# A change to a kernel

A Trainium2 kernel in raw Bass. Each change is traced through the code before it is run; then its result is given, and at the end why.

## The inputs

From the reference program:

~~~python
kernel_name = 'mk_gnn_preln_d1_gnn_r32_480b9d'
_drawn_inputs = setup_inputs
def setup_inputs(seed: int=0):
    np.random.seed(seed)
    _w = jnp.asarray
    def _rec_inputs():
        import jax
        import jax.numpy as jnp
        _gk = jax.random.key(seed)
        x = -0.000202 + 1 * jax.random.normal(jax.random.fold_in(_gk, 1), (50000, 128), jnp.float32)
        src = jax.random.randint(jax.random.fold_in(_gk, 2), (50000,), 0, 50000, jnp.int32)
        dst = jax.random.randint(jax.random.fold_in(_gk, 3), (50000,), 0, 50000, jnp.int32)
        _o = jnp.argsort(dst, stable=True)
        src = src[_o]
        dst = dst[_o]
        edge_type_32 = jax.random.randint(jax.random.fold_in(_gk, 12), (50000,), 0, 32, jnp.int32)
        edge_weight1 = jax.random.uniform(jax.random.fold_in(_gk, 13), (50000, 1), jnp.float32, 0.0, 0.999998)
        return (x, src, dst, edge_type_32, edge_weight1)
    x, src, dst, edge_type_32, edge_weight1 = _rec_inputs()
    def _L0_gnn_setup():
        import jax, jax.numpy as jnp
        import numpy as np
        N, E, D, F, R, B = (50000, 50000, 128, 128, 32, 8)
        key = jax.random.key(seed)
        ks = jax.random.split(key, 9)
        h = jax.random.normal(ks[0], (N, D), dtype=jnp.float32)
        src = jax.random.randint(ks[1], (E,), 0, N, dtype=jnp.int32)
        dst = jax.random.randint(ks[2], (E,), 0, N, dtype=jnp.int32)
        etype = jax.random.randint(ks[3], (E,), 0, R, dtype=jnp.int32)
        norm = jax.random.uniform(ks[4], (E, 1), dtype=jnp.float32)
        weight = jax.random.normal(ks[5], (B, D, F), dtype=jnp.float32) * (2.0 / (D + F)) ** 0.5
        w_comp = jax.random.normal(ks[6], (R, B), dtype=jnp.float32) * (2.0 / (R + B)) ** 0.5
        loop_weight = jax.random.normal(ks[7], (D, F), dtype=jnp.float32) * (2.0 / (D + F)) ** 0.5
        h_bias = jnp.zeros((F,), dtype=jnp.float32)
        return {'h': h, 'src': src, 'dst': dst, 'etype': etype, 'norm': norm, 'weight': weight, 'w_comp': w_comp, 'loop_weight': loop_weight, 'h_bias': h_bias}
    _L0_gnn_all = _L0_gnn_setup()
    _L0_gnn_in = {k: v for k, v in _L0_gnn_all.items() if k in ('weight', 'w_comp', 'loop_weight', 'h_bias')}
    del _L0_gnn_all
    return {'x': x, 'src': src, 'dst': dst, 'edge_type_32': edge_type_32, 'edge_weight1': edge_weight1, 'L0_gnn_weight': _L0_gnn_in['weight'], 'L0_gnn_w_comp': _L0_gnn_in['w_comp'], 'L0_gnn_loop_weight': _L0_gnn_in['loop_weight'], 'L0_gnn_h_bias': _L0_gnn_in['h_bias']}
def setup_inputs(seed=0):
    import zlib
    import numpy as np
    out = dict(_drawn_inputs(seed))
    spreads = {'L0_gnn_h_bias': (0.0, 0.1)}
    factors = {}
    for name, (base, spread) in spreads.items():
        noise = np.random.default_rng([zlib.crc32(name.encode()), seed]).standard_normal(out[name].shape)
        drawn = base * np.exp(spread * noise) if base else spread * noise
        out[name] = jnp.asarray(drawn.astype(out[name].dtype))
    for name, factor in factors.items():
        out[name] = (out[name] * factor).astype(out[name].dtype)
    return out
~~~

## The kernel

This version passes the check below. Parts that the changes do not touch are left out, as marked.

~~~python
from contextlib import ExitStack
import numpy as np
import concourse.bass as bass
from concourse import mybir
ALU = mybir.AluOpType
ACT = mybir.ActivationFunctionType
F32 = mybir.dt.float32
BF16 = mybir.dt.bfloat16
F16 = mybir.dt.float16
I32 = mybir.dt.int32
AX_X = mybir.AxisListType.X
P = 128
G = 4
# ... lines 14 to 25 stand in the diff
PREP_STEPS = 14
PICK_STEP = PREP + EARLY * PREP_STEPS
# ... lines 28 to 33 stand in the diff
    for g in range(first, count):
        step(g, g // ring, g % ring)
def hold(eng, passed):
# ... lines 37 to 43 left out
def is_before(g, n):
    return isinstance(g, int) and g < n
def tiles_of(edges):
# ... lines 47 to 53 stand in the diff
    EP = NT * P
    B = weight.shape[0]
    R = mix_weight.shape[0] // G
    F = loop_weight.shape[1]
# ... lines 58 to 74 stand in the diff
    with ctx:
        def sb(name, shape, dt=F32):
            return ctx.enter_context(nc.sbuf_tensor(name, shape, dt))
        def psum(name, shape, dt=F32):
            return ctx.enter_context(nc.psum_tensor(name, shape, dt))
        def sem(name):
            return ctx.enter_context(nc.semaphore(name))
        iota_i = sb("iota_i", [P, P], I32)
        part_i = sb("part_i", [P, 1], I32)
        iota_n = sb("iota_n", [P, P])
        part_f = sb("part_f", [P, 1])
# ... lines 86 to 90 left out
        win_i = sb("win_i", [P, BINS], I32)
        win_off = sb("win_off", [P, BINS])
        w_all = sb("w_all", [P, B, F])
        w_loop = sb("w_loop", [P, F])
        w_mix = sb("w_mix", [P, G * B])
        src_all = sb("src_all", [P, NT], I32)
        type_bc = sb("type_bc", [P, 2, TYPES, P], I32)
        kind_i = sb("kind_i", [P, 1], I32)
        kind_f = sb("kind_f", [P, 1])
        norm_all = sb("norm_all", [P, NT])
        dst_i = sb("dst_i", [P, NT], I32)
        dst_f = sb("dst_f", [P, NT])
# ... lines 103 to 109 stand in the diff
        signs = sb("signs", [P, SPAN, NT], BF16)
        below_sum = sb("below_sum", [P, SPAN])
        in_bin = sb("in_bin", [P, SPAN])
        bin_n = sb("bin_n", [P, BINS])
        bin_count = sb("bin_count", [P, SPAN, BINS], F16)
        bad16 = sb("bad16", [P, 1], F16)
        ones16 = sb("ones16", [P, 1], F16)
        falls = sb("falls", [P, NT])
        bad = sb("bad", [P, 4])
        hist = sb("hist", [1, BINS + 1])
        ones_row = sb("ones_row", [1, BINS])
        upto = sb("upto", [1, BINS])
# ... lines 122 to 128 stand in the diff
        mode_i = sb("mode_i", [1, 1], I32)
        xg = sb("xg", [P, RING, G, D])
        stats = sb("stats", [P, RING, DV, 6])
# ... lines 132 to 137 left out
        idx = sb("idx", [P, RING, G], I32)
# ... lines 139 to 142 left out
        z = sb("z", [P, RING, 3, F])
        u = sb("u", [P, RING, F])
        sum_a = sb("sum_a", [P, RING, F])
        sum_b = sb("sum_b", [P, RING, F])
        msg = sb("msg", [P, RING, G, C])
        xw = sb("xw", [P, LRING, G, D])
        nstats = sb("nstats", [P, NRING, G, 6])
        nmv = sb("nmv", [P, NRING, G, 2])
        nstd = sb("nstd", [P, NRING, G])
        nrstd = sb("nrstd", [P, NRING, G])
# ... lines 153 to 161 stand in the diff
        ccur = sb("ccur", [P, C])
        cdst = sb("cdst", [P, P])
        ceq = sb("ceq", [P, P])
        cwork = sb("cwork", [P, P])
        cc = sb("cc", [P, 8])
        cidx = sb("cidx", [P, 1], I32)
        y_ps = [psum(f"y_ps{r}", [P, B, F]) for r in range(RING)]
        hT_ps = psum("hT_ps", [P, G, P])
        mix_ps = psum("mix_ps", [P, 512])
        free_first, free_next = (NT - 3) % RING, (NT - 2) % RING
        win_ps = [y_ps[free_first][:, 0:G, :], y_ps[free_first][:, G:2 * G, :],
                  y_ps[free_next][:, 0:G, :], y_ps[free_next][:, G:2 * G, :]]
        hwT_ps = [hT_ps[:, :, :], mix_ps[:, :].rearrange("p (t e) -> p t e", t=G)]
        s_iotas = sem("s_iotas")
        passed = {e: sem(f"passed_{e}") for e in ("sp", "pool", "dve")}
        s_step = sem("s_step")
# ... lines 178 to 184 left out
        s_weights = sem("s_weights")
        s_loop = sem("s_loop")
        s_share = sem("s_share")
# ... lines 188 to 193 stand in the diff
        s_start = sem("s_start")
        s_table = sem("s_table")
        s_idx = sem("s_idx")
# ... lines 197 to 205 left out
        s_mix = sem("s_mix")
        s_relu = sem("s_relu")
        s_mix_ps = sem("s_mix_ps")
# ... lines 209 to 219 left out
        s_stored = [sem(f"s_stored{q}") for q in range(RING)]
        c_zero = sem("c_zero")
        c_zero_st = sem("c_zero_st")
        c_load = sem("c_load")
# ... lines 224 to 230 left out
        c_own = sem("c_own")
# ... lines 232 to 235 left out
        n_x = [sem(f"n_x{q}") for q in range(LRING)]
        n_seg = [sem(f"n_seg{q}") for q in range(LRING)]
# ... lines 238 to 250 left out
        X_WIN = x[0:(NW - 1) * P, :].rearrange("(w p) d -> p w d", p=P)
        OUT_WIN = out[0:(NW - 1) * P, :].rearrange("(w p) d -> p w d", p=P)
        LAST_FULL = NW - 1 - (NGW - 1) * G
        block = ctx.enter_context(nc.Block())
        @block.sync
        def _(sp):
            def load_types(c):
                if c >= 2:
                    sp.wait_ge(s_hot, (c - 1) * TYPES)
                groups = min(TYPES, NG - c * TYPES)
                for j in range(G):
                    sp.dma_start(type_bc[R * j:R * j + R, c % 2, 0:groups, :],
                                 type_rows[j:j + 1, c * TYPES:c * TYPES + groups, :].to_broadcast([R, groups, P])
                                 ).then_inc(s_types[c % 2], 16)
            sp.dma_start(src_all[:, 0:FIRST], src[:, 0:FIRST]).then_inc(s_src_first, 16)
            sp.dma_start(src_all[:, FIRST:NT], src[:, FIRST:NT]).then_inc(s_src, 16)
# ... lines 267 to 276 stand in the diff
                if g == 1:
# ... lines 278 to 297 stand in the diff
                if g == MODE_STORE:
# ... lines 299 to 306 stand in the diff
            sp.wait_ge(s_table, 16)
            compact = sp.value_load(mode, min_val=0, max_val=1)
# ... lines 309 to 320 stand in the diff
                for q in range(LRING):
                    sp.wait_ge(n_seg[q], 16 * G)
                    load_windows(q, q, row_tab, c_reload)
            def store_results(g, q, full=G, last=0):
                r = q % NRING
                sp.wait_ge(n_res, g + 1)
                if full:
                    sp.dma_start(OUT_WIN[:, bass.ds(g * G, full), :], res[:, r, 0:full, :]).then_inc(n_out[r], 16)
                if last:
                    sp.dma_start(out[(NW - 1) * P:N, :], res[0:last, r, full, :]).then_inc(n_out[r], 16)
            def reload_windows(g, n, q, full=G, last=0):
                store_results(g - LRING, q)
                load_windows(g, q, row_tab, n_seg[q], full, last)
            sweep(sp, NGW - 1, reload_windows, LRING, LRING, LRING)
            last_g = NGW - 1
            reload_windows(last_g, last_g // LRING, last_g % LRING, LAST_FULL, LAST)
            for g in range(NGW - LRING, last_g):
                store_results(g, g % NRING)
            store_results(last_g, last_g % NRING, LAST_FULL, LAST)
            for r in range(NRING):
                sp.wait_ge(n_out[r], 16 * (len(range(r, NGW, NRING)) + (r == last_g % NRING and LAST_FULL > 0)))
        @block.gpsimd
        def _(pool):
            nc.gpsimd.iota(iota_i[:, :], [[1, P]], base=0, channel_multiplier=0).then_inc(s_iotas, 1)
            nc.gpsimd.iota(part_i[:, :], [[0, 1]], base=0, channel_multiplier=1).then_inc(s_iotas, 1)
            nc.gpsimd.iota(win_i[:, :], [[P, BINS]], base=0, channel_multiplier=0).then_inc(s_iotas, 1)
            pool.wait_ge(s_src_first, 16)
            def add_pair(t, r):
                pool.wait_ge(s_z, t + 1)
                nc.gpsimd.tensor_tensor(u[:, r, :], z[:, r, 0, :], z[:, r, 1, :], ALU.add).then_inc(s_u, 1)
            def dst_column(g, n, q):
                if not is_before(g, RING):
                    pool.wait_ge(s_stored[q], n * 16)
                nc.gpsimd.tensor_copy(msg[:, q, :, F:C], dst_c[:, bass.ds(g * G, G)].unsqueeze(2)).then_inc(s_dst_col, 1)
            def gains(g, q):
# ... lines 356 to 359 left out
                    pool.wait_ge(s_mix, g - (RING - 1))
                nc.gpsimd.tensor_tensor(gain[:, q, :], norm_all[:, bass.ds(g * G, G)], rstd[:, q, :],
                                        ALU.mult).then_inc(s_gain, 1)
# ... lines 363 to 370 stand in the diff
                for w in range(EARLY):
                    if g == PREP + w * PREP_STEPS - 4:
                        ask_x(w)
                    if g == PICK_STEP - 7 + w:
                        pool.wait_ge(n_seg[w], 16 * G)
                        relative(w, 0, w, n_rel)
            def gathers(g, n, q):
                if not beyond(g, NG):
# ... lines 379 to 382 left out
                    nc.gpsimd.tensor_copy(idx[:, q, :], src_all[:, bass.ds(g * G, G)]).then_inc(s_idx, 1)
# ... lines 384 to 388 left out
                for j in range(G):
                    if g == 2 and j == G - 1:
                        add_pair(0, 0)
                    if not beyond(g, NG):
                        nc.gpsimd.indirect_dma_start(
                            xg[:, q, j, :], None, x, bass.IndirectOffsetOnAxis(ap=idx[:, q, j:j + 1], axis=0)
# ... lines 395 to 406 left out
            sweep(pool, NG, gathers)
            gathers(NG, NG // RING, NG % RING)
            for g in range(EARLY, EARLY + 2):
                ask_x(g)
            gathers(NG + 1, (NG + 1) // RING, (NG + 1) % RING)
            for g in range(EARLY + 2, LRING):
                ask_x(g)
            pool.wait_ge(s_table, 16)
            compact = pool.value_load(mode, min_val=0, max_val=1)
# ... lines 416 to 422 stand in the diff
                    nc.gpsimd.indirect_dma_start(
                        ccur[:, :], None, msgs, bass.IndirectOffsetOnAxis(ap=cidx[:, :], axis=0)).then_inc(c_cur, 16)
                    pool.wait_ge(c_new, t + 1)
                    hold(pool, passed["pool"])
                    nc.gpsimd.indirect_dma_start(
                        msgs, bass.IndirectOffsetOnAxis(ap=cidx[:, :], axis=0), ccur[:, :], None).then_inc(c_st, 16)
                    pool.wait_ge(c_st, t * 16 + 16)
                pool.wait_ge(c_reload, LRING * G * 16)
                pool.wait_ge(n_pick, PICKED)
                for g in range(EARLY):
                    relative(g, 0, g, c_rel)
                pool.wait_ge(c_pick, PICKED)
            def load_x(g, n, q, full=G, last=0):
                pool.wait_ge(n_res, g - LRING + 1)
                if full:
                    pool.dma_start(xw[:, q, 0:full, :], X_WIN[:, bass.ds(g * G, full), :]).then_inc(n_x[q], 16)
                if last:
                    pool.dma_start(xw[0:last, q, full, :], x[(NW - 1) * P:N, :]).then_inc(n_x[q], 16)
                window_relative(g - LAG, round_before(n, q, LAG, LRING), (q - LAG) % LRING)
            LAG = 3
            def window_relative(g, n, q, windows=G):
                pool.wait_ge(n_seg[q], n * (16 * G) + 16 * windows)
                if not is_before(g, NRING):
                    pool.wait_ge(n_pick, g - (NRING - 1))
                relative(g, n, q, n_rel, windows)
# ... lines 448 to 457 left out
        def _(act):
# ... lines 459 to 485 left out
            def window_std(g, q):
                r = q % NRING
                act.wait_ge(n_mv, g + 1)
                nc.scalar.activation(nstd[:, r, :], nmv[:, r, :, 1], ACT.Sqrt, bias=eps_col[:, 0:1]).then_inc(n_std, 1)
# ... lines 490 to 493 left out
            def window_hT(g, q):
# ... lines 495 to 498 left out
                nc.scalar.activation(hwT[:, r, :, :], hwT_ps[q % 2], ACT.Copy).then_inc(n_hT_sb, 1)
# ... lines 500 to 510 left out
            def step(g, n, q):
# ... lines 512 to 514 left out
                def normalised(tiles):
                    for j in tiles:
                        nc.scalar.activation(h[:, q, j, :], xg[:, q, j, :], ACT.Relu,
                                             bias=neg_mean[:, q, j:j + 1]).then_inc(s_relu, 1)
# ... lines 519 to 542 left out
            act.dma_start(dst_i[:, :], dst).then_inc(s_dst, 16)
            act.dma_start(next_i[:, :], dst_next).then_inc(s_dst, 16)
            act.dma_start(w_mix[:, :], mix_weight).then_inc(s_weights, 16)
            act.dma_start(w_all[:, :, :], weight.rearrange("b d f -> d b f")).then_inc(s_weights, 16)
# ... lines 547 to 578 left out
        def _(pe):
            def count_bins(half):
                counts = y_ps[RING - 1][0:1, 0:B // 2, :].rearrange("p b f -> p (b f)")
# ... lines 582 to 589 left out
            def products(g, q, j):
# ... lines 591 to 598 left out
                elif j == RING - 1:
# ... lines 600 to 602 left out
            def step(g, n, q):
# ... lines 604 to 608 left out
                messages(0)
                messages(1)
                messages(2)
# ... lines 612 to 617 stand in the diff
                    count_bins(0)
                pe.wait_ge(s_relu, g * G + G)
                for j in range(G):
                    mm = nc.tensor.transpose(hT_ps[:, j, :], h[:, q, j, :], ident[:, :])
                mm.then_inc(s_hT, 1)
                messages(3)
            step(0, 0, 0)
            count_bins(1)
            sweep(pe, NG - 1, step, first=1)
            step(NG - 1, (NG - 1) // RING, (NG - 1) % RING)
            def window_transposes(g, q):
                pe.wait_ge(n_h, g + 1)
                for j in range(G):
                    mm = nc.tensor.transpose(hwT_ps[q % 2][:, j, :], hw[:, q % NRING, j, :], ident[:, :])
                mm.then_inc(n_hT, 1)
            pe.wait_ge(s_table, 16)
            compact = pe.value_load(mode, min_val=0, max_val=1)
            pe.wait_ge(s_hT_sb, NG)
            window_transposes(0, 0)
            products(NG - 1, (NG - 1) % RING, 0)
            products(NG - 1, (NG - 1) % RING, 1)
            pe.wait_ge(s_mix, NG)
            window_transposes(1, 1)
            products(NG - 1, (NG - 1) % RING, 2)
            products(NG - 1, (NG - 1) % RING, 3)
            with pe.If(compact > 0):
                pe.wait_ge(n_hT_sb, 2)
                with pe.Fori(0, NT) as t:
# ... lines 646 to 648 left out
                    nc.tensor.matmul(mix_ps[:, 0:F], ceq[:, :], cm[:, 0:F], start=True, stop=True).then_inc(c_sum, 1)
                pe.wait_ge(c_pick, PICKED)
            def window_sums(g, q, windows=G):
                r = q % NRING
                pe.wait_ge(n_hT_sb, g + 1)
                pe.wait_ge(n_pick, g + 1)
                if not is_before(g, NRING):
                    pe.wait_ge(n_res, g - (NRING - 1))
# ... lines 657 to 668 stand in the diff
                window_transposes(g, q)
                window_sums(g - 1, (q - 1) % LRING)
            pe.wait_ge(s_loop, 16 * 3)
            window_sums(0, 0)
            sweep(pe, NGW, node_step, LRING, LRING, 2)
            g = NGW - 1
            window_sums(g, g % LRING, LAST_FULL + 1)
        @block.vector
        def _(dve):
            nc.vector.memset(ones[:, :], 1.0)
            nc.vector.memset(eps_col[:, :], EPS).then_inc(s_consts, 1)
            nc.vector.memset(ones16[:, :], 1.0)
            nc.vector.memset(ones_row[:, :], 1.0)
            dve.wait_ge(s_iotas, 3)
            nc.vector.tensor_copy(iota_n[:, :], iota_i[:, :])
            nc.vector.tensor_copy(part_f[:, :], part_i[:, :])
            nc.vector.tensor_copy(win_off[:, :], win_i[:, :])
            nc.vector.tensor_scalar(kind_i[:, :], part_i[:, :], R - 1, None, ALU.bitwise_and).then_inc(s_step, 1)
            dve.wait_ge(s_step, 1)
            nc.vector.tensor_scalar(ident[:, :], iota_n[:, :], part_f[:, 0:1], None, ALU.is_equal)
            nc.vector.tensor_scalar(below[:, :], iota_n[:, :], part_f[:, 0:1], None, ALU.is_lt)
            nc.vector.tensor_copy(kind_f[:, :], kind_i[:, :])
# ... lines 691 to 712 stand in the diff
                dve.wait_ge(s_below, hi)
                if half == 0:
                    nc.vector.tensor_scalar(in_bin[:, 0:1], below_sum[:, 0:1], 0.5, NT / 2, ALU.mult, ALU.add)
                else:
                    nc.vector.tensor_scalar(bad[:, 1:2], below_sum[:, SPAN - 1:SPAN], NT - 0.5, None,
                                            ALU.is_lt).then_inc(s_step, 1)
                lo1 = max(lo, 1)
                nc.vector.tensor_tensor(in_bin[:, lo1:hi], below_sum[:, lo1:hi], below_sum[:, lo1 - 1:hi - 1],
                                        ALU.subtract).then_inc(s_share, 1)
# ... lines 722 to 728 stand in the diff
                    ins = nc.vector.tensor_scalar(bin_count[:, k, :], bin_n[:, :], bins[:, k:k + 1], in_bin[:, k:k + 1],
                                                  ALU.is_equal, ALU.mult)
                ins.then_inc(s_bins, 1)
            def copy_hist():
                dve.wait_ge(s_hist, 1)
                nc.vector.tensor_copy(hist[:, :], y_ps[RING - 1][0:1, 0:B // 2, :].rearrange("p b f -> p (b f)")[
                    :, 0:BINS + 1]).then_inc(s_meta, 1)
# ... lines 736 to 765 stand in the diff
                                                      in1=first, op0=ALU.mult, op1=ALU.add)
            def sum_high(g, q, j, base):
                r, before = (q * G + j) % RING, g * (3 * G) + 3 * j + (base - 5)
                if base == 5:
                    dve.wait_ge(s_z_high, g * G + j + 1)
                    first = z[:, r, 2, :]
                    if not is_before(g, 1) or j >= RING:
                        dve.wait_ge(s_msg, g * G + j - (RING - 1))
                else:
                    dve.wait_ge(s_b, before)
                    first = sum_b[:, r, :]
                add(sum_b[:, r, :], r, mix[:, q, j, :], base, first).then_inc(s_b, 1)
            def sum_low(g, q, j, base):
                r, before = (q * G + j) % RING, g * (2 * G) + 2 * j + (base - 2)
                if base == 2:
                    dve.wait_ge(s_u, g * G + j + 1)
                    first = u[:, r, :]
                else:
                    dve.wait_ge(s_b, g * (3 * G) + 3 * j + 3)
                    dve.wait_ge(s_a, before)
                    first = sum_a[:, r, :]
                add(sum_a[:, r, :], r, mix[:, q, j, :], base, first).then_inc(s_a, 1)
            def message(g, n, q, j):
                r = (q * G + j) % RING
                if j == 0 and not is_before(g, RING):
                    dve.wait_ge(s_stored[q], n * 16)
                dve.wait_ge(s_a, g * (2 * G) + 2 * j + 2)
                nc.vector.tensor_tensor(msg[:, q, j, 0:F], sum_a[:, r, :], sum_b[:, r, :], ALU.add).then_inc(s_msg, 1)
# ... lines 794 to 823 left out
            def one_hot(g, q):
# ... lines 825 to 828 left out
                nc.vector.tensor_scalar(hotT[:, q, :], type_bc[:, g // TYPES % 2, g % TYPES, :], kind_f[:, 0:1], None,
                                        ALU.is_equal).then_inc(s_hot, 1)
            def means(g, q):
# ... lines 832 to 841 stand in the diff
                r = q % NRING
                if 0 in tiles:
                    dve.wait_ge(n_x[q], n * 16 + 16 * x_loads)
                for j in tiles:
                    nc.vector.bn_stats(nstats[:, r, j, :], xw[:, q, j, :]).then_inc(n_bn, 1)
            def window_rows(g, q, first=0, windows=G):
# ... lines 848 to 851 left out
                return picks(r, first, windows)
# ... lines 853 to 862 left out
            def window_shift(g, q):
                r = q % NRING
                dve.wait_ge(n_rstd, g + 1)
                nc.vector.scalar_tensor_tensor(out=shift[:, r, :], in0=nmv[:, r, :, 0], scalar=-1.0,
                                               in1=nrstd[:, r, :], op0=ALU.mult, op1=ALU.mult).then_inc(n_shift, 1)
            def early_windows(g):
                k, odd = (g - PREP) // 2, (g - PREP) % 2
                w, o = k // (PREP_STEPS // 2), k % (PREP_STEPS // 2)
                if not odd and 0 <= w < EARLY:
                    if o < G:
                        window_stats(w, 0, w, range(o, o + 1))
                    elif o == G:
                        window_means(w, w)
                    elif o == G + 1:
# ... lines 877 to 879 left out
                w, j = (g - PICK_STEP) // (2 * G), (g - PICK_STEP) % (2 * G) // 2
                if not odd and 0 <= w < PICKED:
# ... lines 882 to 884 left out
            def step(g, n, q):
                more, here = not beyond(g, NG - 1), not beyond(g, NG)
# ... lines 887 to 893 left out
                if more:
                    means(g + 1, (q + 1) % RING)
                tile_slot(g, n, q, 2, False)
# ... lines 897 to 902 stand in the diff
                                            ALU.mult).then_inc(s_mix, 1)
                tile_slot(g, n, q, 3, False)
                if more:
# ... lines 906 to 922 left out
            sweep(dve, NG - 1, step, first=1)
            step(NG - 1, (NG - 1) // RING, (NG - 1) % RING)
            dve.wait_ge(s_table, 16)
            compact = dve.value_load(mode, min_val=0, max_val=1)
            step(NG, NG // RING, NG % RING)
            last = NG - 1, (NG - 1) // RING, (NG - 1) % RING
            sum_low(last[0], last[2], G - 1, 2)
# ... lines 930 to 938 stand in the diff
                    nc.vector.tensor_copy(cc[:, 7:8], cz[:, F:C]).then_inc(c_zero, 1)
                    dve.wait_ge(c_zero_st, w * 16 + 16)
                    hold(dve, passed["dve"])
                with dve.Fori(0, NT) as t:
                    tile_dst = cm[:, F:C]
                    dve.wait_ge(c_load, t * 16 + 16)
                    nc.vector.tensor_scalar(cdst[:, :], ones[:, :], tile_dst, None, ALU.mult).then_inc(c_dst, 1)
# ... lines 946 to 952 stand in the diff
                    dve.wait_ge(c_step, t * 7 + 4)
                    nc.vector.tensor_reduce(cc[:, 0:1], cwork[:, :], AX_X, ALU.add).then_inc(c_step, 1)
                    dve.wait_ge(c_step, t * 7 + 5)
                    nc.vector.scalar_tensor_tensor(out=cc[:, 2:3], in0=cc[:, 0:1], scalar=1.0, in1=cc[:, 1:2],
                                                   op0=ALU.min, op1=ALU.max).then_inc(c_step, 1)
# ... lines 958 to 964 stand in the diff
                    nc.vector.tensor_tensor(ccur[:, 0:F], ccur[:, 0:F], mix_ps[:, 0:F], ALU.add).then_inc(c_new, 1)
                dve.wait_ge(c_rel, EARLY)
                for g in range(PICKED):
                    picks(g, 0, G).then_inc(c_pick, 1)
            def results(g, n, q, windows=G):
                r = q % NRING
                dve.wait_ge(n_y, g + 1)
                if not is_before(g, NRING):
                    dve.wait_ge(n_out[r], n * (16 * LRING // NRING) + 16 * (q // NRING))
                nc.vector.scalar_tensor_tensor(out=res[:, r, 0:windows, :], in0=win_ps[r][:, 0:windows, :], scalar=0.0,
                                               in1=xw[:, q, 0:windows, :], op0=ALU.max,
                                               op1=ALU.add).then_inc(n_res, 1)
            def node_step(g, n, q, windows=G, x_loads=1):
                ahead, ahead_n, ahead_q = g + 1, round_after(n, q, LRING), (q + 1) % LRING
# ... lines 979 to 982 left out
                window_rows(ahead, ahead_q, 0, windows).then_inc(n_pick, 1)
                window_means(ahead, ahead_q)
                if not is_before(g, EARLY - 1):
                    results(g - 2, round_before(n, q, 2, LRING), (q - 2) % LRING)
                window_rstd(ahead, ahead_q)
            results(0, 0, 0)
            window_rows(PICKED, PICKED).then_inc(n_pick, 1)
            sweep(dve, NGW - 2, node_step, LRING, LRING, EARLY - 1)
            g = NGW - 2
            node_step(g, g // LRING, g % LRING, LAST_FULL + 1, 1 + (LAST_FULL > 0))
            window_shift(NGW - 1, (NGW - 1) % LRING)
            for g in (NGW - 3, NGW - 2):
                results(g, g // LRING, g % LRING)
            g = NGW - 1
            results(g, g // LRING, g % LRING, LAST_FULL + 1)
def kernel(**inputs):
# ... lines 999 to 1002 left out
    def give(name, a):
        arrays[name] = np.ascontiguousarray(a)
        args.append(nc.dram_tensor(name, arrays[name].shape, mybir.dt.from_np(arrays[name].dtype),
                                   kind="ExternalInput").ap())
    N = inputs["x"].shape[0]
    tiles = tiles_of(inputs["src"].shape[0])
    def edge_row(name, pad):
        a = inputs[name].reshape(-1)
        rows = np.full((P * tiles,), pad, a.dtype)
        rows[0:a.shape[0]] = a
        return rows
    def group_cols(name, pad):
        return edge_row(name, pad).reshape(tiles // G, P, G).transpose(1, 0, 2).reshape(P, tiles)
# ... lines 1016 to 1021 stand in the diff
    for j in range(G):
        mix_weight[j * R:j * R + R, j * B:j * B + B] = w_comp
    give("x", inputs["x"])
    give("src", group_cols("src", 0))
    give("dst_cols", group_cols("dst", pad_node(N)))
    give("dst", dst)
# ... lines 1028 to 1033 stand in the diff
    give("bias", inputs["L0_gnn_h_bias"])
    args.append(nc.dram_tensor("out", inputs["x"].shape, F32, kind="ExternalOutput").ap())
    build_layer(nc, *args)
    r = run_bass_kernel_spmd(nc, [arrays], core_ids=[0])
    return r.results[0]["out"]
~~~

## The check

Each version is built for the chip and then run in the instruction-level simulator with its race detector on. The run must end, and the outputs must be finite and agree with the reference within bounds. A version can fail by a data race, a semaphore race, a deadlock, NaN or inf, wrong values, a read of memory that it has not written, or a refusal by the build. The simulator fills memory that was never written with NaN and refuses most reads of bytes that still belong to an earlier tile.

## Change 1, to the kernel above

~~~diff
--- before.py
+++ after.py
@@ -14,12 +14,13 @@
 RING = 3
 TYPES = 7
 EPS = 1e-5
-CHUNKS = 2
+HALVES = 2
 FIRST = 8
 DV = 2
 NRING = 4
 LRING = 8
-SEG_P = 96
+HALF = P // 2
+SEG_P = 104
 EARLY = 4
 PICKED = 3
 PREP = 7
@@ -28,6 +29,7 @@
 SEG_STEP = 44
 MODE_STORE = 40
 SPAN = 8
+CROWD_STEP = 18
 ROW_STEPS = 8
 ROW_EVERY = 4
 def sweep(eng, count, step, ring=RING, peel=5, first=0):
@@ -47,7 +49,7 @@
     return -(-edges // (P * G)) * G
 def pad_node(nodes):
     return -(-nodes // P) * P
-def build_layer(nc, x, src, dst_cols, dst, dst_next, type_rows, norm, weight, mix_weight, loop_weight, bias, out):
+def build_layer(nc, x, src, dst_cols, dst, dst_next, type_rows, norm, dst_far, weight, mix_weight, loop_weight, bias, out):
     N, D = x.shape
     NT = src.shape[1]
     NG = NT // G
@@ -58,17 +60,18 @@
     NW = -(-N // P)
     LAST = N - (NW - 1) * P
     NGW = -(-NW // G)
-    SEG = SEG_P * CHUNKS
+    SEG = SEG_P * HALVES
+    FRONT = P
     BINS = NGW * G + SPAN
     EARLY_ROWS = LRING * G * SEG
     DST_PAD = pad_node(N)
-    NODE_ROWS = (NW + 1) * P
-    DUMMY = EP + NODE_ROWS
+    NODES = FRONT + EP + P
+    DUMMY = NODES + (NW + 1) * P
     ROWS = DUMMY + P
     C = F + 1
     assert D == P and F == P and R * G == P and 2 * G * P <= 1024 and B == 8
-    assert EARLY_ROWS <= 4 * RING * G * P and NG > PICK_STEP + 2 * G * PICKED
-    assert DST_PAD == NW * P and BINS <= 511 and NG > RING and NGW > LRING and LRING % NRING == 0
+    assert EARLY_ROWS <= 5 * RING * G * P and NG > PICK_STEP + 2 * G * PICKED
+    assert SEG_P < FRONT and DST_PAD == NW * P and BINS <= 511 and NG > RING and NGW > LRING and LRING % NRING == 0
     msgs = nc.dram_tensor("msgs", [ROWS, C], F32, kind="Internal").ap()
     mode = nc.dram_tensor("mode", [1, 1], I32, kind="Internal").ap()
     ctx = ExitStack()
@@ -103,7 +106,12 @@
         dst_c = sb("dst_c", [P, NT], I32)
         next_i = sb("next_i", [P, 1], I32)
         next_f = sb("next_f", [P, 1])
+        dst_far_i = sb("dst_far_i", [P, NT], I32)
+        half_off = sb("half_off", [P, NGW * G, HALVES])
+        crowded = sb("crowded", [P, 1])
+        crowded16 = sb("crowded16", [P, 1], F16)
         first_bin = sb("first_bin", [P, 1], I32)
+        first_dst = sb("first_dst", [P, 1], I32)
         first_binf = sb("first_binf", [P, 1])
         bins = sb("bins", [P, SPAN])
         limits = sb("limits", [P, SPAN])
@@ -122,7 +130,6 @@
         start = sb("start", [1, BINS])
         start_c = sb("start_c", [1, BINS])
         node_row = sb("node_row", [1, BINS])
-        big = sb("big", [1, BINS])
         row_tab = sb("row_tab", [1, BINS], I32)
         early_tab = sb("early_tab", [1, LRING * G], I32)
         mode_f = sb("mode_f", [1, 4])
@@ -153,9 +160,9 @@
         shift = sb("shift", [P, NRING, G])
         hw = sb("hw", [P, NRING, G, D])
         hwT = sb("hwT", [P, NRING, G, P])
-        seg = sb("seg", [P, LRING, G, CHUNKS, C])
-        rel = sb("rel", [SEG_P, NRING, G, CHUNKS])
-        pick = sb("pick", [P, NRING, G, CHUNKS, P])
+        seg = sb("seg", [P, LRING, G, HALVES, C])
+        rel = sb("rel", [SEG_P, NRING, G, HALVES])
+        pick = sb("pick", [P, NRING, G, HALVES, HALF])
         res = sb("res", [P, NRING, G, F])
         cz = sb("cz", [P, C])
         cm = sb("cm", [P, C])
@@ -188,6 +195,11 @@
         s_floats = sem("s_floats")
         s_meta = sem("s_meta")
         s_limits = sem("s_limits")
+        s_far = sem("s_far")
+        s_front = sem("s_front")
+        s_front_st = sem("s_front_st")
+        s_crowded = sem("s_crowded")
+        s_crowded_sum = sem("s_crowded_sum")
         s_below = sem("s_below")
         s_bins = sem("s_bins")
         s_hist = sem("s_hist")
@@ -267,10 +279,11 @@
             load_types(0)
             sp.dma_start(norm_all[:, :], norm).then_inc(s_norm, 16)
             sp.dma_start(dst_c[:, :], dst_cols).then_inc(s_dst_c, 16)
+            sp.dma_start(dst_far_i[:, :], dst_far).then_inc(s_far, 16)
             def store_messages(g, n, q):
                 sp.wait_ge(s_msg, g * G + G)
                 sp.wait_ge(s_dst_col, g + 1)
-                sp.dma_start(msgs[g * G * P:(g + 1) * G * P, :].rearrange("(p t) c -> p (t c)", t=G),
+                sp.dma_start(msgs[FRONT + g * G * P:FRONT + (g + 1) * G * P, :].rearrange("(p t) c -> p (t c)", t=G),
                              msg[:, q, :, :].rearrange("p t c -> p (t c)")).then_inc(s_stored[q], 16)
                 if g % TYPES == 0 and (g // TYPES + 1) * TYPES < NG:
                     load_types(g // TYPES + 1)
@@ -278,20 +291,22 @@
                     load_node_constants()
             def load_node_constants():
                 sp.dma_start(w_loop[:, :], loop_weight).then_inc(s_loop, 16)
-                sp.dma_start(seg[SEG_P:SEG_P + 1, :, :, CHUNKS - 1, 0:F].rearrange("p q j f -> p (q j) f"),
-                             bias.rearrange("(a b f) -> a b f", a=1, b=1).to_broadcast([1, LRING * G, F])
+                sp.dma_start(seg[SEG_P:SEG_P + 1, :, :, :, 0:F].rearrange("p q j c f -> p (q j c) f"),
+                             bias.rearrange("(a b f) -> a b f", a=1, b=1).to_broadcast([1, LRING * G * HALVES, F])
                              ).then_inc(s_loop, 16)
                 sp.wait_ge(s_consts, 1)
-                sp.dma_start(pick[SEG_P:SEG_P + 1, :, :, CHUNKS - 1, :].rearrange("p r j n -> p (r j) n"),
+                sp.dma_start(pick[SEG_P:SEG_P + 1, :, :, :, :].rearrange("p r j c n -> p (r j) (c n)"),
                              ones[SEG_P:SEG_P + 1, :].unsqueeze(1).to_broadcast([1, NRING * G, P])).then_inc(s_loop, 16)
+                sp.wait_ge(s_front, 1)
+                sp.dma_start(msgs[0:FRONT, :], cz[:, :]).then_inc(s_front_st, 16)
             def load_windows(g, q, table, done, full=G, last=0):
                 windows = full + (last > 0)
                 _, rows = nc.values_load_multi_w_load_instructions(
                     table[0:1, bass.ds(g * G, windows)], (mybir.EngineType.SP,), min_val=0, max_val=ROWS - SEG,
-                    skip_runtime_bounds_check_because="first_row is clamped to EP - SEG or counts compacted rows")
+                    skip_runtime_bounds_check_because="a window's row is clamped to the edges' rows or counts compacted rows")
                 for j, row in enumerate(rows):
-                    sp.dma_start(seg[0:SEG_P, q, j, :, :].rearrange("p c f -> p (c f)"),
-                                 msgs[bass.ds(row, SEG), :].rearrange("(p c) f -> p (c f)", c=CHUNKS)
+                    sp.dma_start(seg[0:SEG_P, q, j, :, :],
+                                 msgs[bass.ds(row, SEG), :].rearrange("(c p) f -> p c f", c=HALVES)
                                  ).then_inc(done, 16)
             for g in range(NG):
                 store_messages(g, g // RING, g % RING)
@@ -299,8 +314,9 @@
                     sp.wait_ge(s_start, 1)
                     sp.dma_start(mode, mode_i[:, :]).then_inc(s_table, 16)
                 if g == SEG_STEP:
+                    sp.wait_ge(s_front_st, 16)
                     for q in range(RING):
-                        sp.wait_ge(s_stored[q], 16 * 4)
+                        sp.wait_ge(s_stored[q], 16 * 5)
                 if 0 <= g - SEG_STEP < LRING:
                     early = g - SEG_STEP
                     load_windows(early, early, early_tab, n_seg[early])
@@ -309,12 +325,12 @@
             for q in range(RING):
                 sp.wait_ge(s_stored[q], 16 * len(range(q, NG, RING)))
             with sp.If(compact > 0):
-                with sp.Fori(0, NW + 2) as w:
+                with sp.Fori(0, NW + 3) as w:
                     sp.wait_ge(c_zero, w + 1)
                     hold(sp, passed["sp"])
-                    sp.dma_start(msgs[bass.ds(w * P + EP, P), :], cz[:, :]).then_inc(c_zero_st, 16)
+                    sp.dma_start(msgs[bass.ds(w * P + (FRONT + EP), P), :], cz[:, :]).then_inc(c_zero_st, 16)
                 with sp.Fori(0, NT) as t:
-                    sp.dma_start(cm[:, :], msgs[bass.ds(t * P, P), :]).then_inc(c_load, 16)
+                    sp.dma_start(cm[:, :], msgs[bass.ds(t * P + FRONT, P), :]).then_inc(c_load, 16)
                     sp.wait_ge(c_st, t * 16 + 16)
                     hold(sp, passed["sp"])
                 sp.wait_ge(n_rel, EARLY)
@@ -363,8 +379,8 @@
             def relative(g, n, q, done, windows=G):
                 r = q % NRING
                 nc.gpsimd.tensor_tensor(rel[:, r, 0:windows, :], seg[0:SEG_P, q, 0:windows, :, F],
-                                        win_off[0:SEG_P, bass.ds(g * G, windows)].unsqueeze(2).to_broadcast(
-                                            [SEG_P, windows, CHUNKS]), ALU.subtract).then_inc(done, 1)
+                                        half_off[0:SEG_P, bass.ds(g * G, windows), :],
+                                        ALU.subtract).then_inc(done, 1)
             def ask_x(g):
                 pool.dma_start(xw[:, g, :, :], X_WIN[:, g * G:(g + 1) * G, :]).then_inc(n_x[g], 16)
             def early_windows(g):
@@ -416,7 +432,7 @@
             for t in range((NG - 1) * G, NT):
                 add_pair(t, t % RING)
             with pool.If(compact > 0):
-                pool.wait_ge(c_zero_st, (NW + 2) * 16)
+                pool.wait_ge(c_zero_st, (NW + 3) * 16)
                 with pool.Fori(0, NT) as t:
                     pool.wait_ge(c_idx, t + 1)
                     hold(pool, passed["pool"])
@@ -612,6 +628,9 @@
                 pe.wait_ge(s_hot, g + 1)
                 if not is_before(g, 1):
                     pe.wait_ge(s_mix, g)
+                if g == CROWD_STEP:
+                    pe.wait_ge(s_crowded, 1)
+                    nc.tensor.matmul(mix_ps[0:1, 0:1], ones16[:, :], crowded16[:, :], start=True, stop=True)
                 nc.tensor.matmul(mix_ps[:, P:P + G * B], hotT[:, q, :], w_mix[:, :],
                                  start=True, stop=True).then_inc(s_mix_ps, 1)
                 if is_before(g, 1):
@@ -657,12 +676,12 @@
                 else:
                     pe.wait_ge(s_a, 2 * (NT - 2 + g // 2))
                 for j in range(windows):
-                    y = win_ps[r][:, j, :]
-                    nc.tensor.matmul(y, hwT[:, r, j, :], w_loop[:, :], start=True, stop=False)
-                    nc.tensor.matmul(y, pick[:, r, j, 0, :][0:SEG_P], seg[0:SEG_P, q, j, 0, 0:F],
-                                     start=False, stop=False)
-                    mm = nc.tensor.matmul(y, pick[:, r, j, 1, :][0:SEG_P + 1], seg[0:SEG_P + 1, q, j, 1, 0:F],
-                                          start=False, stop=True)
+                    nc.tensor.matmul(win_ps[r][:, j, :], hwT[:, r, j, :], w_loop[:, :], start=j == 0, stop=False)
+                for j in range(windows):
+                    for c in range(HALVES):
+                        mm = nc.tensor.matmul(win_ps[r][:, j, :][c * HALF:(c + 1) * HALF],
+                                              pick[:, r, j, c, :][0:SEG_P + 1], seg[0:SEG_P + 1, q, j, c, 0:F],
+                                              start=False, stop=j == windows - 1)
                 mm.then_inc(n_y, 1)
             def node_step(g, n, q):
                 pe.wait_ge(n_hT_sb, g - 1)
@@ -691,22 +710,24 @@
             nc.vector.tensor_scalar(bin_n[:, :], win_off[:, :], 1.0 / P, None, ALU.mult).then_inc(s_step, 1)
             def bin_limits():
                 dve.wait_ge(s_dst, 32)
+                nc.vector.tensor_scalar(first_dst[:, :], dst_i[:, 0:1], HALF, None, ALU.add).then_inc(s_step, 1)
                 nc.vector.tensor_copy(dst_f[:, :], dst_i[:, :]).then_inc(s_floats, 1)
                 nc.vector.tensor_copy(next_f[:, :], next_i[:, :])
-                nc.vector.tensor_scalar(first_bin[:, :], dst_i[:, 0:1], P.bit_length() - 1, None,
+                dve.wait_ge(s_step, 3)
+                nc.vector.tensor_scalar(first_bin[:, :], first_dst[:, :], P.bit_length() - 1, None,
                                         ALU.logical_shift_right).then_inc(s_step, 1)
-                dve.wait_ge(s_step, 3)
+                dve.wait_ge(s_step, 4)
                 nc.vector.tensor_copy(first_binf[:, :], first_bin[:, :]).then_inc(s_step, 1)
-                dve.wait_ge(s_step, 4)
+                dve.wait_ge(s_step, 5)
                 nc.vector.tensor_scalar(bins[:, :], iota_n[:, 0:SPAN], first_binf[:, 0:1], None, ALU.add).then_inc(s_step, 1)
-                dve.wait_ge(s_step, 5)
-                nc.vector.tensor_scalar(limits[:, :], bins[:, :], float(P), P - 0.5, ALU.mult,
+                dve.wait_ge(s_step, 6)
+                nc.vector.tensor_scalar(limits[:, :], bins[:, :], float(P), HALF - 0.5, ALU.mult,
                                         ALU.add).then_inc(s_limits, 1)
             def check_order():
                 nc.vector.tensor_tensor(falls[:, 0:NT - 1], dst_f[:, 0:NT - 1], dst_f[:, 1:NT], ALU.is_gt)
                 nc.vector.tensor_tensor(falls[:, NT - 1:NT], dst_f[:, NT - 1:NT], next_f[:, :],
                                         ALU.is_gt).then_inc(s_step, 1)
-                dve.wait_ge(s_step, 6)
+                dve.wait_ge(s_step, 7)
                 nc.vector.tensor_reduce(bad[:, 0:1], falls[:, :], AX_X, ALU.max).then_inc(s_step, 1)
             def bin_counts(half):
                 lo, hi = half * (SPAN // 2), (half + 1) * (SPAN // 2)
@@ -722,7 +743,7 @@
                 dve.wait_ge(s_share, 2 * half + 1)
                 nc.vector.tensor_scalar(in_bin[:, lo1:hi], in_bin[:, lo1:hi], 0.5, None, ALU.mult).then_inc(s_share, 1)
                 if half == 1:
-                    dve.wait_ge(s_step, 8)
+                    dve.wait_ge(s_step, 9)
                     nc.vector.tensor_tensor(bad16[:, :], bad[:, 0:1], bad[:, 1:2], ALU.max)
                 dve.wait_ge(s_share, 2 * half + 2)
                 for k in range(lo, hi):
@@ -736,30 +757,44 @@
             def row_step(k):
                 if k == 0:
                     dve.wait_ge(s_meta, 1)
-                    nc.vector.tensor_tensor_scan(upto[:, :], ones_row[:, :], hist[:, 0:BINS], 0.0, ALU.mult, ALU.add)
+                    nc.vector.memset(cz[:, 0:F], 0.0)
+                    nc.vector.memset(cz[:, F:C], -1.0).then_inc(s_front, 1)
+                    dve.wait_ge(s_far, 16)
+                    nc.vector.tensor_scalar(dst_far_i[:, :], dst_far_i[:, :], HALF.bit_length() - 1, None,
+                                            ALU.arith_shift_right).then_inc(s_step, 1)
                 elif k == 1:
-                    nc.vector.tensor_scalar(node_row[:, :], win_off[0:1, :], float(EP), None, ALU.add)
-                    nc.vector.tensor_scalar(big[:, :], hist[:, 0:BINS], float(SEG), None, ALU.is_gt).then_inc(s_step, 1)
+                    nc.vector.tensor_scalar(dst_i[:, :], dst_i[:, :], HALF.bit_length() - 1, None,
+                                            ALU.logical_shift_right).then_inc(s_step, 1)
+                    nc.vector.tensor_copy(half_off[:, :, 0], win_off[:, 0:NGW * G])
                 elif k == 2:
-                    dve.wait_ge(s_step, 9)
-                    nc.vector.tensor_reduce(mode_f[:, 0:1], big[:, :], AX_X, ALU.max)
+                    dve.wait_ge(s_step, 11)
+                    nc.vector.tensor_tensor(falls[:, :], dst_i[:, :], dst_far_i[:, :], ALU.is_equal).then_inc(s_step, 1)
+                    nc.vector.tensor_scalar(half_off[:, :, 1], win_off[:, 0:NGW * G], float(HALF), None, ALU.add)
                 elif k == 3:
-                    nc.vector.tensor_tensor(start[:, :], upto[:, :], hist[:, 0:BINS], ALU.subtract).then_inc(s_step, 1)
+                    dve.wait_ge(s_step, 12)
+                    nc.vector.tensor_reduce(crowded[:, :], falls[:, :], AX_X, ALU.max).then_inc(s_step, 1)
+                    dve.wait_ge(s_step, 13)
+                    nc.vector.tensor_copy(crowded16[:, :], crowded[:, :]).then_inc(s_crowded, 1)
                 elif k == 4:
-                    dve.wait_ge(s_step, 10)
+                    nc.vector.tensor_tensor_scan(upto[:, :], ones_row[:, :], hist[:, 0:BINS], 0.0, ALU.mult,
+                                                 ALU.add).then_inc(s_step, 1)
+                    nc.vector.tensor_scalar(node_row[:, :], win_off[0:1, :], float(NODES + HALF - SEG_P), None, ALU.add)
+                elif k == 5:
+                    dve.wait_ge(s_step, 14)
+                    nc.vector.tensor_scalar(start_c[:, :], upto[:, :], float(EP - SEG_P), float(FRONT - SEG_P),
+                                            ALU.min, ALU.add).then_inc(s_step, 1)
+                    dve.wait_ge(s_crowded_sum, 1)
                     nc.vector.tensor_tensor(mode_f[:, 1:2], mode_f[:, 0:1], hist[:, BINS:BINS + 1], ALU.add)
-                    nc.vector.tensor_scalar(start_c[:, :], start[:, :], float(EP - SEG), None,
-                                            ALU.min).then_inc(s_step, 1)
-                elif k == 5:
-                    dve.wait_ge(s_step, 11)
+                    nc.vector.tensor_scalar(early_tab[:, :], upto[:, 0:LRING * G], float(EARLY_ROWS - SEG_P),
+                                            float(FRONT - SEG_P), ALU.min, ALU.add)
+                elif k == 6:
+                    dve.wait_ge(s_step, 15)
                     nc.vector.tensor_scalar(mode_f[:, 2:3], mode_f[:, 1:2], 0.5, None, ALU.is_gt)
-                    nc.vector.tensor_scalar(early_tab[:, :], start[:, 0:LRING * G], float(EARLY_ROWS - SEG), None, ALU.min)
-                elif k == 6:
-                    nc.vector.tensor_tensor(upto[:, :], node_row[:, :], start_c[:, :], ALU.subtract).then_inc(s_step, 1)
+                    nc.vector.tensor_tensor(start[:, :], node_row[:, :], start_c[:, :], ALU.subtract).then_inc(s_step, 1)
                 else:
-                    dve.wait_ge(s_step, 12)
+                    dve.wait_ge(s_step, 16)
                     nc.vector.tensor_copy(mode_i[:, :], mode_f[:, 2:3])
-                    nc.vector.scalar_tensor_tensor(out=row_tab[:, :], in0=upto[:, :], scalar=mode_f[0:1, 2:3],
+                    nc.vector.scalar_tensor_tensor(out=row_tab[:, :], in0=start[:, :], scalar=mode_f[0:1, 2:3],
                                                    in1=start_c[:, :], op0=ALU.mult, op1=ALU.add).then_inc(s_start, 1)
             def add(acc, r, c, base, first):
                 return nc.vector.scalar_tensor_tensor(out=acc, in0=y_ps[r][:, base, :], scalar=c[:, base:base + 1],
@@ -832,10 +867,10 @@
                 dve.wait_ge(s_bn, g * (2 * DV) + 2 * DV)
                 nc.vector.tensor_scalar(neg_mean[:, q, 0:DV], mv[:, q, :, 0], -1.0, None, ALU.mult).then_inc(s_mean, 1)
             def picks(r, first, windows):
-                shape = [SEG_P, (windows - first) * CHUNKS, P]
+                shape = [SEG_P, (windows - first) * HALVES, HALF]
                 return nc.vector.tensor_tensor(
                     pick[0:SEG_P, r, first:windows, :, :].rearrange("p j c n -> p (j c) n"),
-                    iota_n[0:SEG_P, :].unsqueeze(1).to_broadcast(shape),
+                    iota_n[0:SEG_P, 0:HALF].unsqueeze(1).to_broadcast(shape),
                     rel[:, r, first:windows, :].rearrange("p j c -> p (j c)").unsqueeze(2).to_broadcast(shape),
                     ALU.is_equal)
             def window_stats(g, n, q, tiles, x_loads=1):
@@ -897,6 +932,8 @@
                 if here:
                     dve.wait_ge(s_gain, g + 1)
                     dve.wait_ge(s_mix_ps, g + 1)
+                    if g == CROWD_STEP:
+                        nc.vector.tensor_copy(mode_f[:, 0:1], mix_ps[0:1, 0:1]).then_inc(s_crowded_sum, 1)
                     nc.vector.tensor_tensor(mix[:, q, :, :],
                                             mix_ps[:, P:P + G * B].rearrange("p (t b) -> p t b", t=G),
                                             gain[:, q, :].unsqueeze(2).to_broadcast([P, G, B]),
@@ -930,9 +967,9 @@
             sum_low(last[0], last[2], G - 1, 3)
             message(*last, G - 1)
             with dve.If(compact > 0):
-                nc.vector.memset(cz[:, 0:F], 0.0)
-                nc.vector.tensor_scalar(cz[:, F:C], part_f[:, :], -float(P), None, ALU.add).then_inc(c_own, 1)
-                with dve.Fori(0, NW + 2) as w:
+                dve.wait_ge(s_front_st, 16)
+                nc.vector.tensor_scalar(cz[:, F:C], part_f[:, :], -2.0 * P, None, ALU.add).then_inc(c_own, 1)
+                with dve.Fori(0, NW + 3) as w:
                     dve.wait_ge(c_own, w + 1)
                     nc.vector.tensor_scalar(cz[:, F:C], cz[:, F:C], float(P), None, ALU.add).then_inc(c_own, 1)
                     dve.wait_ge(c_own, w + 2)
@@ -946,7 +983,7 @@
                     dve.wait_ge(c_row, t + 1)
                     nc.vector.tensor_scalar(ceq[:, :], hT_ps[:, 0, :], tile_dst, None, ALU.is_equal).then_inc(c_step, 1)
                     nc.vector.tensor_scalar(cc[:, 1:2], tile_dst, N - 0.5, None, ALU.is_gt).then_inc(c_step, 1)
-                    nc.vector.scalar_tensor_tensor(out=cc[:, 3:4], in0=part_f[:, :], scalar=float(DUMMY - EP),
+                    nc.vector.scalar_tensor_tensor(out=cc[:, 3:4], in0=part_f[:, :], scalar=float(DUMMY - NODES),
                                                    in1=tile_dst, op0=ALU.add, op1=ALU.subtract).then_inc(c_step, 1)
                     dve.wait_ge(c_step, t * 7 + 3)
                     nc.vector.tensor_tensor(cwork[:, :], ceq[:, :], below[:, :], ALU.mult).then_inc(c_step, 1)
@@ -958,7 +995,7 @@
                     dve.wait_ge(c_step, t * 7 + 6)
                     nc.vector.tensor_tensor(cc[:, 4:5], cc[:, 2:3], cc[:, 3:4], ALU.mult).then_inc(c_step, 1)
                     dve.wait_ge(c_step, t * 7 + 7)
-                    nc.vector.scalar_tensor_tensor(out=cidx[:, :], in0=tile_dst, scalar=float(EP), in1=cc[:, 4:5],
+                    nc.vector.scalar_tensor_tensor(out=cidx[:, :], in0=tile_dst, scalar=float(NODES), in1=cc[:, 4:5],
                                                    op0=ALU.add, op1=ALU.add).then_inc(c_idx, 1)
                     dve.wait_ge(c_cur, t * 16 + 16)
                     dve.wait_ge(c_sum, t + 1)
@@ -1016,6 +1053,8 @@
     dst = edge_row("dst", pad_node(N)).reshape(P, tiles)
     dst_next = np.full((P, 1), pad_node(N), dst.dtype)
     dst_next[0:P - 1, 0] = dst[1:P, 0]
+    dst_far = np.full((P * tiles,), -1, dst.dtype)
+    dst_far[0:inputs["dst"].size - SEG_P] = inputs["dst"].reshape(-1)[SEG_P:]
     w_comp = inputs["L0_gnn_w_comp"]
     R, B = w_comp.shape
     mix_weight = np.zeros((G * R, G * B), w_comp.dtype)
@@ -1028,6 +1067,7 @@
     give("dst_next", dst_next)
     give("type_rows", edge_row("edge_type_32", 0).reshape(tiles // G, P, G).transpose(2, 0, 1))
     give("norm", group_cols("edge_weight1", 0))
+    give("dst_far", dst_far.reshape(P, tiles))
     give("weight", inputs["L0_gnn_weight"])
     give("mix_weight", mix_weight)
     give("loop_weight", inputs["L0_gnn_loop_weight"])
~~~

### Trace

1. Hunks in order.
- Constants: `HALVES = 2`, `HALF = 64`, `SEG_P = 104`, `CROWD_STEP = 18`.
- Signature: new input `dst_far`.
- Layout: `SEG = 208`, `FRONT = 128`, `NODES`, `DUMMY`, `ROWS`; asserts.
- SBUF: new `dst_far_i`, `half_off`, `crowded`, `crowded16`, `first_dst`; `big` goes; `rel`, `pick` reshaped.
- Semaphores: `s_far`, `s_front`, `s_front_st`, `s_crowded`, `s_crowded_sum`.
- SP: loads `dst_far`, stores at `FRONT + ...`, bias and ones rows for both halves, front rows stored, window load order, wait 16*5, compact offsets.
- Pool: `relative` reads `half_off`; zero count NW + 3.
- PE: crowd matmul into `mix_ps[0:1, 0:1]`; window sums split in half outputs.
- DVE: bin limits, `s_step` numbers, row steps, picks, crowd copy, compact offsets.
- Host: builds `dst_far`.

2. Sizes: NT = 392, NG = 98, EP = 50176, NW = 391, NGW = 98, LAST_FULL = 2, BINS = 400. NODES = 50432, DUMMY = 50432 + 50176 = 100608, ROWS = 100736. Early: 32*208 = 6656 <= 5*3*512 = 7680. `pick` shrinks from 16 KiB to 8 KiB per partition, more than `half_off` (3136 B) and `dst_far_i` (1568 B) add. Space is no issue.

3. Are the `s_step` numbers right? `kind_i` gives 1 and `bin_n` 2. `first_dst` 3, `first_bin` 4, `first_binf` 5, `bins` 6, `falls` 7, `bad[:, 0:1]` 8, `bad[:, 1:2]` 9; the waits 3, 4, 5, 6, 7, 9 match. Row steps: `dst_far_i` 10, `dst_i` 11 (wait 11), `falls` 12 (wait 12), `crowded` 13 (wait 13), `upto` 14 (wait 14), `start_c` 15 (wait 15), `start` 16 (wait 16). All increments come from one engine, in order.

4. Is every read inside row steps covered? `node_row` (k = 4) comes before `start_c` on the queue and is read in k = 6 after wait 15: covered. `mode_f[:, 1:2]` is written in k = 5 after the instruction that gives 15, so wait 15 does not cover its read in k = 6. The Trainium skill's Vector page says the DRAIN does not make a same-engine read-after-write safe without a semaphore or an intervening operation. Here `early_tab` follows at once, and the row steps are spaced by `ROW_EVERY = 4`; in between the DVE stream runs tile slots with `dve.wait_ge(s_a, ...)` and `dve.wait_ge(s_b, ...)` on increments of its own later instructions. Those waits cover the write. The call site of `row_step` is left out, so this rests on the spacing. `mode_f[:, 2:3]` precedes `start` (16) and is covered.

5. Do bins mean the right thing? Bin = (dst + 64) >> 7; limits = 128*bin + 63.5, the same boundary. `upto[w]` counts dst < 128w + 64, the start of window w's second half. `start_c = min(upto, 50072) + 24`, so chunk 0 holds the 104 edges before the boundary and chunk 1 the 104 after. For w = 0, upto near 64: row 88 to 295; rows 88 to 127 are front rows with dst -1, and `rel` is -1, matched by no pick. For w = 390 upto is at most 50000, so the clamp never shifts it. Padding 50048 lies in bin 391. Neighbouring halves give `rel` outside 0..63.

6. Does the crowd test match? Edge i and edge i + 104 with equal dst >> 6 means more than 104 edges in a half. The tail of `dst_far` is -1, which an arithmetic shift keeps at -1, while padding is 782: no false hit. The in-place shift of `dst_i` comes after `first_dst` and `dst_f` read it on the same engine. Uniform drawing gives about 64 per half, so mode 0 is expected.

7. Early loads: at g = 44 SP waits `s_stored[q]` for 80, which is 15 groups, 7680 rows. The clamp puts the last row at 24 + 6552 + 208 = 6784, below 128 + 7680. `s_front_st` 16 covers rows 0 to 127. `early_tab` is ordered by `s_start` at g = 40.

8. Could SP hang at `sp.wait_ge(s_front, 1)`? It runs after the store of g = 1. The message of g = 5 needs the store of g = 2, so row step 0 must be issued before that point on DVE. The call site is left out. `copy_hist` must empty `y_ps[RING - 1]` early for products to use that bank, so row step 0 can run early. Later constraints: PE at g = 18 waits `s_crowded` (k = 3) and k = 5 waits `s_crowded_sum` from DVE's g = 18. With four groups between steps, k = 3 by 18 puts k = 0 no later than 6; a start at 4 gives 16 for k = 3, 24 for k = 5 and 32 for k = 7, before 40. No printed line shows a cycle, but this stays the main uncertainty.

9. Crowd matmul: `mix_ps` is one bank. PE has waited `s_mix` 18, so readers are done. The following start clears bits, not data; DVE copies column 0 after `s_mix_ps` 19, and PE's next write waits `s_mix` 19, given by the instruction after the copy. fp16 operands [P, 1] are legal.

10. Window sums: each `win_ps[r]` is one 2 KiB bank. The j = 0 loop matmul clears bits of the bank in all four quadrants; j = 1..3 find clear bits and overwrite. The PSUM page allows this idiom for disjoint columns. Half products then add to partitions 0..63 and 64..127 where bits are set; output starts 0 and 64 are quadrant starts. Row 104 holds bias and ones for both c, so each output row gets the bias once. `s_loop` still collects three DMAs: 48. The bias view has 8*4*2 = 64 rows, the ones view 16 x 128: shapes agree.

11. `half_off` is written in k = 1 and 2 before `s_start`; Pool reads it after `n_seg`, which SP raises only after `s_start`. Shapes [104, 4, 2] agree. Pick shape [104, 8, 64] agrees with `iota_n[:, 0:64]`.

12. Compact path: zero blocks start at 50304 and 394 of them end at 100736 = ROWS. Own column starts at p - 256, first block p - 128, second p, which is NODES. `node_row` = NODES + 128w - 40 puts chunk 1 at NODES + 128w + 64. `cz` is rewritten only after `s_front_st`. SP, DVE and Pool counts all use NW + 3.

13. Weighing: no fault is certain. The riskiest new access is the front-row store with its `s_front` wait in SP's early stream, which the early row step should close; the shared-bank sums are closed by `start=j == 0`. A pass is forecast, with a hang as the leading alternative.

Verdict before the run: it passes the check (chance of passing: 77 in 100).

### Result

The version passed the check. It also gave the right result on a Trainium2 chip.

## Why change 1 passed

A near version failed with a data race:

~~~text
PsumBankConflict: PSUM bank conflict (core 0): DVE READ(mix_ps) and the earlier PE WRITE(mix_ps) both use PSUM bank 7, partitions 0-31, and nothing orders them: the earlier instruction is PE instruction #243 and engine DVE is only synchronized with PE instructions through #242.
Prior Instruction I-13457 :  PE Matmult wait:S[s_crowded]>=1 out=[dt.float32@mix_ps_set:[[512, 1], [1, 1]]] in=[dt.float16@crowded16_set:[[1, 128], [1, 1]], dt.float16@ones16_set:[[1, 128], [1, 1]]] start_tensor_calc=True stop_tensor_calc=True tile_size=(128, 32) tile_position=(0, 0)  update:S[s_crowded_sum]++1
[cut]
~~~

From that version to this one (the hunks that bear on the fault; one other is left out):

~~~diff
--- before.py
+++ after.py
@@ -629,12 +629,11 @@
                 if not is_before(g, 1):
                     pe.wait_ge(s_mix, g)
+                if g == CROWD_STEP:
+                    pe.wait_ge(s_crowded, 1)
+                    nc.tensor.matmul(mix_ps[0:1, 0:1], ones16[:, :], crowded16[:, :], start=True, stop=True)
                 nc.tensor.matmul(mix_ps[:, P:P + G * B], hotT[:, q, :], w_mix[:, :],
                                  start=True, stop=True).then_inc(s_mix_ps, 1)
                 if is_before(g, 1):
                     count_bins(0)
-                if g == CROWD_STEP:
-                    pe.wait_ge(s_crowded, 1)
-                    nc.tensor.matmul(mix_ps[0:1, 0:1], ones16[:, :], crowded16[:, :],
-                                     start=True, stop=True).then_inc(s_crowded_sum, 1)
                 pe.wait_ge(s_relu, g * G + G)
                 for j in range(G):
@@ -786,5 +785,5 @@
                                             ALU.min, ALU.add).then_inc(s_step, 1)
                     dve.wait_ge(s_crowded_sum, 1)
-                    nc.vector.tensor_tensor(mode_f[:, 1:2], mix_ps[0:1, 0:1], hist[:, BINS:BINS + 1], ALU.add)
+                    nc.vector.tensor_tensor(mode_f[:, 1:2], mode_f[:, 0:1], hist[:, BINS:BINS + 1], ALU.add)
                     nc.vector.tensor_scalar(early_tab[:, :], upto[:, 0:LRING * G], float(EARLY_ROWS - SEG_P),
                                             float(FRONT - SEG_P), ALU.min, ALU.add)
@@ -934,4 +933,6 @@
                     dve.wait_ge(s_gain, g + 1)
                     dve.wait_ge(s_mix_ps, g + 1)
+                    if g == CROWD_STEP:
+                        nc.vector.tensor_copy(mode_f[:, 0:1], mix_ps[0:1, 0:1]).then_inc(s_crowded_sum, 1)
                     nc.vector.tensor_tensor(mix[:, q, :, :],
                                             mix_ps[:, P:P + G * B].rearrange("p (t b) -> p t b", t=G),
~~~

The place most easily broken is the bank of `mix_ps` at `g == CROWD_STEP`. It holds both the crowd count in `mix_ps[0:1, 0:1]` and the mixture columns that DVE reads in the same group.

The near version issued the crowd matmul after the one that raises `s_mix_ps`. DVE waited only for `s_mix_ps`. The message says exactly this: PE instruction #243 writes bank 7, and DVE is synchronized with PE only through #242. The read it means is likely the one that forms `mix`; the message prints only `DVE READ(mix_ps)`.

Here the crowd matmul comes first, and `.then_inc(s_mix_ps, 1)` sits on the later matmul. The Trainium skill states that matmuls start and complete in program order, so `dve.wait_ge(s_mix_ps, g + 1)`, value 19, covers both. DVE then copies the count to `mode_f[:, 0:1]` ahead of the read that raises `s_mix` to 19. PE writes the bank again only after `pe.wait_ge(s_mix, g)` in group 19. The row step now reads SBUF in place of PSUM, so no late read of the bank is left.

The deciding rule is one of bank and quadrant, from the message and the skill's PSUM page: disjoint columns of one bank do not separate two engines.

The trace in hindsight. The forecast was right. Step 9 decided the case: it puts the crowd matmul after `s_mix` 18, the copy after `s_mix_ps` 19 and the next PE write after `s_mix` 19, which are the values the code gives. It left unsaid that PE's program order lets one increment cover both matmuls. 

Step 8 rested on the left-out call site of `row_step` and guessed a spacing; the pass settles its doubt about a hang. Step 4 also leaned on that call site; the passing runs raised no fault there, but the order itself stays unprinted. The compact branch of step 12 is likely not run, since step 6 expects mode 0. Step 13 named the front-row store as the riskiest access, while the near version broke at the bank of step 9.

To carry over. When a small extra matmul is put into a PSUM bank that another engine already reads, check that the increment the reader waits for is on that matmul or a later one, and that the bank's next write waits for every read, even where the columns are disjoint.
